# Expert weights gathered by indirect DMA on the Pool queue, with block reordering and reuse of a buffer that already holds the expert

A Trainium2 kernel in raw Bass for eight cores, reviewed for correctness before it was run.

## The reference

~~~python
import numpy as np
import jax
import jax.numpy as jnp
def _softmax(x, axis=-1):
    return jax.nn.softmax(x, axis=axis)
def _gelu(x):
    return jax.nn.gelu(x, approximate=True)
def _silu(x):
    return jax.nn.silu(x)
def _sigmoid(x):
    return jax.nn.sigmoid(x)
def _layernorm(x, axis=-1, eps=1e-5):
    m = jnp.mean(x, axis=axis, keepdims=True)
    v = jnp.var(x, axis=axis, keepdims=True)
    return (x - m) / jnp.sqrt(v + eps)
def _scatter_add(tgt, idx, src, axis=0):
    return tgt.at[idx].add(src)
def _segment_sum(src, seg, n):
    return jax.ops.segment_sum(src, seg, n)
kernel_name = 'mk_prb_d1_jaxref_1024_d5c7aa'
def setup_inputs(seed: int = 0):
    np.random.seed(seed)
    _w = jnp.asarray
    def _L0_attn_setup():
        import jax, jax.numpy as jnp
        import numpy as np
        B, S, D_IN, D_OUT, H = (4, 2048, 1024, 1024, 16)
        HD = D_OUT // H
        key = jax.random.key(seed)
        ks = jax.random.split(key, 6)
        s = 1.0 / np.sqrt(D_IN)
        return {'x': jax.random.normal(ks[0], (B, S, D_IN), dtype=jnp.float32), 'Wq': jax.random.uniform(ks[1], (D_IN, D_OUT), jnp.float32, -s, s), 'Wk': jax.random.uniform(ks[2], (D_IN, D_OUT), jnp.float32, -s, s), 'Wv': jax.random.uniform(ks[3], (D_IN, D_OUT), jnp.float32, -s, s), 'Wo': jax.random.uniform(ks[4], (D_OUT, D_OUT), jnp.float32, -s, s), 'bo': jax.random.uniform(ks[5], (D_OUT,), jnp.float32, -s, s)}
    _L0_attn_in = _L0_attn_setup()
    def _L0_ffn_setup():
        import jax, jax.numpy as jnp
        import numpy as np
        H = 1024
        I = 512
        E = 8
        K = 2
        SI = I * 2
        B, S = (2, 1024)
        def _mlp(x, gw, uw, dw):
            return jax.nn.silu(x @ gw.T) * (x @ uw.T) @ dw.T
        key = jax.random.key(seed)
        ks = jax.random.split(key, 9)
        s = 0.02
        return {'x': jax.random.normal(ks[0], (B, S, H), jnp.float32), 'gate_w': jax.random.normal(ks[1], (E, H), jnp.float32) * s, 'lb_bias': jnp.zeros((E,), jnp.float32), 'expert_gate_w': jax.random.normal(ks[2], (E, I, H), jnp.float32) * s, 'expert_up_w': jax.random.normal(ks[3], (E, I, H), jnp.float32) * s, 'expert_down_w': jax.random.normal(ks[4], (E, H, I), jnp.float32) * s, 'shared_gate_w': jax.random.normal(ks[5], (SI, H), jnp.float32) * s, 'shared_up_w': jax.random.normal(ks[6], (SI, H), jnp.float32) * s, 'shared_down_w': jax.random.normal(ks[7], (H, SI), jnp.float32) * s}
    _L0_ffn_in = _L0_ffn_setup()
    _d = {
        "L0_attn_x": _L0_attn_in["x"],
        "L0_attn_Wq": _L0_attn_in["Wq"],
        "L0_attn_Wk": _L0_attn_in["Wk"],
        "L0_attn_Wv": _L0_attn_in["Wv"],
        "L0_attn_Wo": _L0_attn_in["Wo"],
        "L0_attn_bo": _L0_attn_in["bo"],
        "L0_ffn_gate_w": _L0_ffn_in["gate_w"],
        "L0_ffn_lb_bias": _L0_ffn_in["lb_bias"],
        "L0_ffn_expert_gate_w": _L0_ffn_in["expert_gate_w"],
        "L0_ffn_expert_up_w": _L0_ffn_in["expert_up_w"],
        "L0_ffn_expert_down_w": _L0_ffn_in["expert_down_w"],
        "L0_ffn_shared_gate_w": _L0_ffn_in["shared_gate_w"],
        "L0_ffn_shared_up_w": _L0_ffn_in["shared_up_w"],
        "L0_ffn_shared_down_w": _L0_ffn_in["shared_down_w"],
    }
    _x0 = _d["L0_attn_x"]
    _d["L0_attn_x"] = jax.random.normal(jax.random.fold_in(jax.random.key(seed), 1), (2, 8192, 1024), dtype=_x0.dtype)
    del _x0
    return _d
def reference(L0_attn_x, L0_attn_Wq, L0_attn_Wk, L0_attn_Wv, L0_attn_Wo, L0_attn_bo, L0_ffn_gate_w, L0_ffn_lb_bias, L0_ffn_expert_gate_w, L0_ffn_expert_up_w, L0_ffn_expert_down_w, L0_ffn_shared_gate_w, L0_ffn_shared_up_w, L0_ffn_shared_down_w):
    def _L0_attn_ref(x, Wq, Wk, Wv, Wo, bo):
        import jax, jax.numpy as jnp
        import numpy as np
        B, S, D_IN, D_OUT, H = (4, 2048, 1024, 1024, 16)
        HD = D_OUT // H
        b, n, _ = x.shape
        q = (x @ Wq).reshape(b, n, H, HD).transpose(0, 2, 1, 3)
        k = (x @ Wk).reshape(b, n, H, HD).transpose(0, 2, 1, 3)
        v = (x @ Wv).reshape(b, n, H, HD).transpose(0, 2, 1, 3)
        scores = jnp.einsum('bhqd,bhkd->bhqk', q, k) / np.sqrt(HD).astype(np.float32)
        causal = jnp.tril(jnp.ones((n, n), dtype=bool))
        scores = jnp.where(causal, scores, -jnp.inf)
        attn = jax.nn.softmax(scores, axis=-1)
        ctx = jnp.einsum('bhqk,bhkd->bhqd', attn, v)
        ctx = ctx.transpose(0, 2, 1, 3).reshape(b, n, D_OUT)
        return ctx @ Wo + bo
    def _L0_ffn_ref(x, gate_w, lb_bias, expert_gate_w, expert_up_w, expert_down_w, shared_gate_w, shared_up_w, shared_down_w):
        import jax, jax.numpy as jnp
        import numpy as np
        H = 1024
        I = 512
        E = 8
        K = 2
        SI = I * 2
        B, S = (2, 1024)
        def _mlp(x, gw, uw, dw):
            return jax.nn.silu(x @ gw.T) * (x @ uw.T) @ dw.T
        b, s, h = x.shape
        xf = x.reshape(-1, h)
        logits = xf @ gate_w.T + lb_bias
        scores = jax.nn.sigmoid(logits.astype(jnp.float32))
        topw, topi = jax.lax.top_k(scores, K)
        topw = (topw / (topw.sum(-1, keepdims=True) + 1e-08)).astype(x.dtype)
        out = jnp.zeros_like(xf)
        for e in range(E):
            m = topi == e
            sel = m.any(axis=-1)
            cnt = m.sum()
            wmean = (topw * m).sum() / jnp.maximum(cnt, 1).astype(topw.dtype)
            y = _mlp(xf, expert_gate_w[e], expert_up_w[e], expert_down_w[e])
            out = out + jnp.where(sel[:, None], y * wmean, jnp.zeros((), x.dtype))
        out = out.reshape(b, s, h)
        out = out + _mlp(x, shared_gate_w, shared_up_w, shared_down_w)
        return out
    x = L0_attn_x
    xn = _layernorm(x, axis=-1)
    x = x + _L0_attn_ref(xn, L0_attn_Wq, L0_attn_Wk, L0_attn_Wv, L0_attn_Wo, L0_attn_bo) + _L0_ffn_ref(xn, L0_ffn_gate_w, L0_ffn_lb_bias, L0_ffn_expert_gate_w, L0_ffn_expert_up_w, L0_ffn_expert_down_w, L0_ffn_shared_gate_w, L0_ffn_shared_up_w, L0_ffn_shared_down_w)
    return x
~~~

## The kernel before

This version passed the check below.

Parts that the change does not touch are left out, as marked.

~~~python
import numpy as np
import concourse.bass as bass
import concourse.bacc as bacc
import concourse.mybir as mybir
from concourse.bass_utils import run_bass_kernel_spmd
from contextlib import ExitStack
F32 = mybir.dt.float32
BF16 = mybir.dt.bfloat16
I32 = mybir.dt.int32
U32 = mybir.dt.uint32
AF = mybir.ActivationFunctionType
ALU = mybir.AluOpType
AX = mybir.AxisListType
D = 1024
NH = 16
HD = 64
NE = 8
IE = 512
EXP_SHIFT = 2.0
LN_EPS = 1e-5
def units_of(g):
    units = [[(kt, 0, 0)] for kt in range(16 * g)]
# ... lines 23 to 25 left out
    units.append([(16 * g + 8, 256, 0)])
    return units
class SelfCount:
    def __init__(self, eng, sem):
# ... lines 30 to 37 left out
def build_nc(S=8192):
    T = S // 4
    PFX = S
    NKT = PFX // 128
    NQT = T // 128
    NQB = T // 512
    NCH = S // 512
    NCHO = T // 512
    NT = 2 * S // 128
    NBLK = (2 * T - NE) // 256 + NE
    WE = 24 * IE
    UNITS = [units_of(g) for g in range(NQB)]
    NU = [len(u) for u in UNITS]
    NUH = sum(NU)
    NGRP = 8 * NQB
    nc = bacc.Bacc("TRN2", target_bir_lowering=False,
                   dynamic_dma_scratch_size=16384)
    x_b = nc.dram_tensor("x_b", [NCH, 128, 8 * 512], F32, kind="ExternalInput")
    x_o = nc.dram_tensor("x_o", [NCH, 128, 8 * 512], F32, kind="ExternalInput")
    x_own = nc.dram_tensor("x_own", [T, D], F32, kind="ExternalInput")
    wq = nc.dram_tensor("wq", [128, 8 * D], F32, kind="ExternalInput")
    wk = nc.dram_tensor("wk", [128, 8 * D], F32, kind="ExternalInput")
    wv = nc.dram_tensor("wv", [128, 8 * D], F32, kind="ExternalInput")
    wo = nc.dram_tensor("wo", [128, 8 * D], F32, kind="ExternalInput")
    bo = nc.dram_tensor("bo", [1, D], F32, kind="ExternalInput")
    gwT = nc.dram_tensor("gwT", [128, 8 * NE], F32, kind="ExternalInput")
    lb = nc.dram_tensor("lb", [1, NE], F32, kind="ExternalInput")
    wexp = nc.dram_tensor("wexp", [NE, 128, WE], F32, kind="ExternalInput")
    sgwT = nc.dram_tensor("sgwT", [128, 8 * 2 * IE], F32, kind="ExternalInput")
    suwT = nc.dram_tensor("suwT", [128, 8 * 2 * IE], F32, kind="ExternalInput")
    sdwT = nc.dram_tensor("sdwT", [128, 8 * D], F32, kind="ExternalInput")
    msk = nc.dram_tensor("msk", [128, 32], F32, kind="ExternalInput")
    y = nc.dram_tensor("y", [T, D], F32, kind="ExternalOutput")
    k_spill = nc.dram_tensor("k_spill", [8, 128, PFX], BF16, kind="Internal")
    v_spill = nc.dram_tensor("v_spill", [8, 128, NKT * 128], BF16, kind="Internal")
    wbf = nc.dram_tensor("wbf", [NE, 128, WE], BF16, kind="Internal")
    xs = nc.dram_tensor("xs", [NBLK * 256, D], BF16, kind="Internal")
    ys = nc.dram_tensor("ys", [NBLK * 256, D], F32, kind="Internal")
    xsT_d = nc.dram_tensor("xsT_d", [NBLK, 128, 8 * 256], BF16, kind="Internal")
    r_spill = nc.dram_tensor("r_spill", [T, D], F32, kind="Internal")
    es = ExitStack()
    def sb(st, name, shape, dtype):
        return st.enter_context(nc.sbuf_tensor(name, shape, dtype))
    def ps(st, name, shape, dtype=F32):
        return st.enter_context(nc.psum_tensor(name, shape, dtype))
    def sem(name):
        return es.enter_context(nc.semaphore(name))
    ones_mat = sb(es, "ones_mat", [128, 128], BF16)
    ones_col_f = sb(es, "ones_col_f", [128, 1], F32)
    ones_row_f = sb(es, "ones_row_f", [1, 128], F32)
    ones_blk = sb(es, "ones_blk", [128, 32], BF16)
    sel_f = sb(es, "sel_f", [128, 128], F32)
    msk_sb = sb(es, "msk_sb", [128, 32], BF16)
    ones_row_bf = sb(es, "ones_row_bf", [1, 128], BF16)
    eps_col = sb(es, "eps_col", [128, 1], F32)
    lb_sb = sb(es, "lb_sb", [1, NE], F32)
    m1o = sb(es, "m1o", [128, NQT * NE], BF16)
    m2o = sb(es, "m2o", [128, NQT * NE], BF16)
    rs_o = sb(es, "rs_o", [128, NQT], F32)
    nm_o = sb(es, "nm_o", [128, NQT], F32)
    idx1 = sb(es, "idx1", [128, NQT], U32)
    idx2 = sb(es, "idx2", [128, NQT], U32)
    ebi = sb(es, "ebi", [1, NBLK], I32)
    coef1 = sb(es, "coef1", [128, NQT], F32)
    coef2 = sb(es, "coef2", [128, NQT], F32)
    ctmp = sb(es, "ctmp", [128, NQT * NE], F32)
    sc_row = sb(es, "sc_row", [1, 16], F32)
    wmean_row = sb(es, "wmean_row", [1, NE], F32)
    xn_own = sb(es, "xn_own", [128, 8 * T], BF16)
    QW = 8 * T + 8 * D
    qw = sb(es, "qw", [128, QW], BF16)
    q_sb = qw[:, 0:8 * T]
    wq_sb = qw[:, 8 * T:QW]
    with ExitStack() as m:
        wk_sb = sb(m, "wk_sb", [128, 8 * D], BF16)
        wv_sb = sb(m, "wv_sb", [128, 8 * D], BF16)
        xch = [sb(m, f"xch{i}", [128, 8 * 512], BF16) for i in range(2)]
        xoth = [wq_sb[:, i * 4096:(i + 1) * 4096] for i in range(2)]
        x2 = [sb(m, f"x2{i}", [128, 4 * 512], BF16) for i in range(2)]
        xc = [sb(m, f"xc{i}", [128, 1024], F32) for i in range(2)]
        xnp = [sb(m, f"xnp{i}", [128, 8 * 512], BF16) for i in range(2)]
# ... lines 119 to 124 left out
        iot = sb(m, "iot", [128, 40], F32)
        iop = sb(m, "iop", [128, 1], F32)
        sel_m = sb(m, "sel_m", [128, 128], F32)
        sel_q = sb(m, "sel_q", [128, 128], F32)
        csb = sb(m, "csb", [128, NE], F32)
        lbb = sb(m, "lbb", [128, NE], F32)
        st_sb = sb(m, "st_sb", [128, 512], F32)
        nm_sb = sb(m, "nm_sb", [128, 512], F32)
        var_sb = sb(m, "var_sb", [128, 512], F32)
        rs_sb = sb(m, "rs_sb", [128, 512], F32)
        stt = sb(m, "stt", [128, NT * 10], F32)
        trd = sb(m, "trd", [128, NT], F32)
        zer = sb(m, "zer", [128, D], BF16)
        desc8 = sb(m, "desc8", [128, NE], F32)
        thr8 = sb(m, "thr8", [128, NE], F32)
        lt64 = sb(m, "lt64", [128, NE * NE], F32)
        t64 = sb(m, "t64", [128, NE * NE], F32)
        iotj = sb(m, "iotj", [128, 128], F32)
        tri = sb(m, "tri", [128, 128], BF16)
        biot = sb(m, "biot", [1, NBLK], F32)
        ebm = sb(m, "ebm", [1, NBLK * NE], F32)
        ebf = sb(m, "ebf", [1, NBLK], F32)
        mmo = sb(m, "mmo", [128, NQT * NE], BF16)
        nb8 = sb(m, "nb8", [128, NE], F32)
        cum8 = sb(m, "cum8", [128, NE], F32)
        off8 = sb(m, "off8", [128, NE], F32)
        tnm = sb(m, "tnm", [128, NT], F32)
        tvar = sb(m, "tvar", [128, NT], F32)
        trs = sb(m, "trs", [128, NT], F32)
        tr1 = sb(m, "tr1", [128, NT], F32)
        tr2 = sb(m, "tr2", [128, NT], F32)
        wsum = sb(m, "wsum", [128, 16], F32)
        lgt = xc[0]
        sgt = xc[1]
        m1t = x2[0][:, 0:NT * NE]
        m2t = x2[1][:, 0:NT * NE]
        pos = nm_sb[:, 0:NQT * NE]
        tot = nm_sb[:, NQT * NE:2 * NQT * NE]
        pk = nm_sb[:, 2 * NQT * NE:2 * NQT * NE + 2 * NQT]
        rs_t = nm_sb[:, 288:288 + 4 * NQT]
# ... lines 165 to 171 left out
        psV = [ps(m, f"psV{i}", [128, 512]) for i in range(2)]
    cw = sb(es, "cw", [128, 8 * T + 8 * D], BF16)
    ctxT = cw[:, 0:8 * T]
    wo_sb = cw[:, 8 * T:8 * T + 8 * D]
# ... lines 176 to 189 left out
    with ExitStack() as m:
        wgu = [qw[:, i * 16 * IE:(i + 1) * 16 * IE] for i in range(2)]
        wdn = [qw[:, (32 + 8 * i) * IE:(40 + 8 * i) * IE] for i in range(2)]
        sgw = cw[:, 0:8 * 2 * IE]
# ... lines 194 to 250 left out
    s_cumc = sem("s_cumc")
    s_idx = sem("s_idx")
    s_xf = [sem(f"s_xf{i}") for i in range(2)]
    s_xt = sem("s_xt")
# ... lines 255 to 257 left out
    s_xsd = sem("s_xsd")
    s_wbf = sem("s_wbf")
    s_ring = [sem(f"s_ring{i}") for i in range(2)]
    s_smm = sem("s_smm")
# ... lines 262 to 274 left out
    s_r = sem("s_r")
    s_wmb = sem("s_wmb")
    s_coef = sem("s_coef")
    s_wgu = [sem(f"s_wgu{i}") for i in range(2)]
    s_wdn = [sem(f"s_wdn{i}") for i in range(2)]
    s_xsT = [sem(f"s_xsT{i}") for i in range(2)]
    s_gu = sem("s_gu")
    s_silu = sem("s_silu")
    s_h = sem("s_h")
    s_d = sem("s_d")
    s_ya = sem("s_ya")
    s_yv = sem("s_yv")
    s_yst = [sem(f"s_yst{i}") for i in range(4)]
    s_shw = sem("s_shw")
    s_shd = sem("s_shd")
    s_gat = [sem(f"s_gat{i}") for i in range(2)]
    s_c1 = sem("s_c1")
    s_c2 = sem("s_c2")
    pieces = []
    for tb in range(NCHO // 2):
        pieces += [("gu", tb, ic) for ic in range(8)] + [("d", tb, j) for j in range(4)]
    def beside(b):
        at, of = max(b - 4, 0), NBLK - 4
        return pieces[len(pieces) * at // of:len(pieces) * (at + 1) // of] if b >= 4 else []
    def slot(k):
        return k % 7 if k < NQT else (k - NQT) % 3
    def used(k):
        return sum(1 for i in range(k + 1) if slot(i) == slot(k))
    gu_order = [("r", 0, 0), ("r", 0, 1)]
    d_order = []
    for b in range(NBLK):
        if b + 1 < NBLK:
            gu_order += [("r", b + 1, 0), ("r", b + 1, 1)]
        gu_order += [("s", tb, i) for kind, tb, i in beside(b) if kind == "gu"]
        d_order += [("s", tb, i) for kind, tb, i in beside(b) if kind == "d"]
        d_order += [("r", b, 0), ("r", b, 1)]
    gu_order += [("s", tb, ic) for tb in range(NCHO // 2, NCHO) for ic in range(8)]
    d_order += [("s", tb, j) for tb in range(NCHO // 2, NCHO) for j in range(4)]
    gu_at = {item: n for n, item in enumerate(gu_order)}
    d_at = {item: n for n, item in enumerate(d_order)}
    def at_of(idx):
        ci = idx // 2
        if idx % 2 == 0:
            return max(2 * ci - 1, 0)
        return min(2 * ci + 2, 2 * NCH - 1)
    def own_loads(ci):
        return 16 * (ci // 2 + ci % 2)
    def unit0(q):
        return (q // NQB) * NUH + sum(NU[:q % NQB])
    def masked0(q, u):
        return 9 * q + u - (NU[q % NQB] - 9)
    def pool_program(g):
        def load_x(ci):
# ... lines 328 to 378 left out
        g.iota(iotj[:, :], [[1, 128]], channel_multiplier=0,
               allow_small_or_imprecise_dtypes=True).then_inc(s_const, 1)
        g.iota(biot[:, :], [[1, NBLK]], channel_multiplier=0,
               allow_small_or_imprecise_dtypes=True).then_inc(s_const, 1)
        g.wait_ge(s_const, 21)
        for row, half in ((0, 0), (32, 1), (64, 0), (96, 1)):
            g.memset(sel_f[row:row + 1, half * 64:half * 64 + 64], 1.0).then_inc(s_const, 1)
        g.wait_ge(s_const, 25)
        for ci in range(NCH):
# ... lines 388 to 397 left out
                g.wait_ge(s_strip, at_of(2 * ci + 1) + 1)
                load_half(wq_sb, wq, ci % 2, s_wq)
        g.wait_ge(s_vev, 8 * NCH)
        g.wait_ge(s_idx, 3)
        g.wait_ge(s_kst[0], 16 * NCH)
        g.wait_ge(s_kst[1], 16 * NCH)
        g.wait_ge(s_vst[0], 16 * NCH)
        g.wait_ge(s_vst[1], 16 * NCH)
        load_half(wo_sb, wo, 0, s_wo)
        load_half(wo_sb, wo, 1, s_wo)
        g.wait_ge(s_zero, 16 * (NCH - 1))
        def scatter(tt):
            g.wait_ge(s_xt, tt + 1)
            for idx in (idx1, idx2):
                g.indirect_dma_start(
                    out=xs[:, :], out_offset=bass.IndirectOffsetOnAxis(ap=idx[:, tt:tt + 1], axis=0),
                    in_=xt[tt % 3], in_offset=None).then_inc(s_scat[tt % 3], 16)
        def round_weights(half):
            at = half * 64 * WE
            g.dma_start(out=bass.AP(wbf, at, [[WE, 64], [2048, 6], [1, 2048]]),
                        in_=bass.AP(wexp, at, [[WE, 64], [2048, 6], [1, 2048]])
                        ).then_inc(s_wbf, 16)
        for q in range(NGRP):
            for u in range(NU[q % NQB] - 9, NU[q % NQB]):
                n = unit0(q) + u
                at = 8 * T + (n % 5) * 1024
                g.wait_ge(s_exp, n + 1)
                unit = UNITS[q % NQB][u]
                if len(unit) == 1:
                    own = bass.AP(qw, at, [[QW, 128], [512, 2], [1, 32]])
                    by = bass.AP(msk_sb, 0, [[32, 128], [0, 2], [1, 32]])
                else:
                    own = bass.AP(qw, at, [[QW, 128], [512, 2], [unit[1][2], 2], [1, 32]])
                    by = bass.AP(msk_sb, 0, [[32, 128], [0, 2], [0, 2], [1, 32]])
                g.tensor_tensor(own, own, by, ALU.mult).then_inc(s_msk, 1)
            if 2 <= q < NQT + 2:
                scatter(q - 2)
            if q < 2 * NE:
                round_weights(q)
        g.wait_ge(s_pav, 8 * NUH)
        g.wait_ge(s_ctx, NGRP)
        g.dma_start(out=bo_sb[:, :], in_=bo[:, :]).then_inc(s_bo, 16)
        g.wait_ge(s_o, 2 * NQT)
        for dst, src in ((sgw, sgwT), (suw, suwT), (sdw, sdwT)):
            g.dma_start(out=dst, in_=src[:, :]).then_inc(s_shw, 16)
        for i in range(4):
            g.wait_ge(s_yst[i], 16 * len(range(i, 2 * NBLK, 4)))
        for i in range(3, 7):
            g.wait_ge(s_xst3[i], 16 * len(range(i, NQT, 7)))
        for tt in range(NQT):
            if tt >= 2:
                g.wait_ge(s_c1, tt - 1)
                g.wait_ge(s_c2, tt - 1)
            for k, idx in enumerate((idx1, idx2)):
                g.indirect_dma_start(
                    out=gat[2 * (tt % 2) + k][:, :], out_offset=None, in_=ys[:, :],
                    in_offset=bass.IndirectOffsetOnAxis(ap=idx[:, tt:tt + 1], axis=0)
                    ).then_inc(s_gat[tt % 2], 16)
    def pe_program(t):
        def strips(idx):
            ci, other = idx // 2, idx % 2
            n = at_of(idx)
            src = xoth[ci % 2] if other else xch[ci % 2]
            def sums(half):
                for dc in range(4 * half, 4 * half + 4):
                    at = 32 * (dc % 4)
                    t.matmul(psSt[at:at + 32, :], stat_w[:, dc * 32:(dc + 1) * 32],
                             src[:, dc * 512:(dc + 1) * 512], start=(dc < 4), stop=False,
                             tile_position=(0, at), skip_group_check=True)
            def sums_of_squares(half):
                t.wait_ge(s_sq, 2 * n + half + 1)
                for dc in range(4 * half, 4 * half + 4):
                    at = 32 * (dc % 4)
                    ins = t.matmul(psSt[at:at + 32, :], sq_w[:, :],
                                   x2[half][:, (dc % 4) * 512:(dc % 4 + 1) * 512],
                                   start=False, stop=(half == 1),
                                   tile_position=(0, at), skip_group_check=True)
                return ins
            if idx == 0:
                t.wait_ge(s_x0[0], 16)
# ... lines 478 to 698 left out
        def gate_up(b):
            w = b % 2
            t.wait_ge(s_wgu[w], 16 * (b // 2 + 1))
            t.wait_ge(s_xsT[w], 16 * (b // 2 + 1))
            for pair in range(2):
# ... lines 704 to 707 left out
                for dst, at in ((psGx[n % 2], 0), (psUx[n % 2], 8 * IE)):
                    for half in range(2):
                        ic = 2 * pair + half
                        for dc in range(8):
                            col = at + dc * IE + ic * 128
                            ins = t.matmul(dst[:, half * 256:half * 256 + 256],
                                           wgu[w][:, col:col + 128],
                                           xsT[w][:, dc * 256:(dc + 1) * 256],
                                           start=(dc == 0), stop=(dc == 7))
                ins.then_inc(s_gu, 1)
        def down_free(d, hc):
            if d == 0:
# ... lines 720 to 729 left out
        def down(b):
            w = b % 2
            t.wait_ge(s_wdn[w], 16 * (b // 2 + 1))
            t.wait_ge(s_h, gu_at[("r", b, 1)] + 1)
            for j in range(2):
                for hc in range(2):
                    down_free(d_at[("r", b, j)], hc)
                    for ic in range(4):
                        ins = t.matmul(psD[hc][:, :],
                                       h_sb[w][:, ic * 256 + j * 128: ic * 256 + j * 128 + 128],
                                       wdn[w][:, ic * D + hc * 512: ic * D + hc * 512 + 512],
                                       start=(ic == 0), stop=(ic == 3))
                    ins.then_inc(s_d, 1)
        def shared_gate_up(tb, ic):
            n = gu_at[("s", tb, ic)]
            t.wait_ge(s_silu, n - 1)
            t.wait_ge(s_h, n - 1)
            for dst, w in ((psGx[n % 2], sgw), (psUx[n % 2], suw)):
                for dc in range(8):
                    ins = t.matmul(dst[:, :],
                                   w[:, dc * 2 * IE + ic * 128: dc * 2 * IE + ic * 128 + 128],
                                   xn_own[:, dc * T + tb * 512: dc * T + tb * 512 + 512],
                                   start=(dc == 0), stop=(dc == 7))
            ins.then_inc(s_gu, 1)
        def shared_down(tb, j):
            t.wait_ge(s_h, gu_at[("s", tb, 7)] + 1)
            for hc in range(2):
                down_free(d_at[("s", tb, j)], hc)
                for ic in range(8):
                    ins = t.matmul(psD[hc][:, :],
                                   hs_sb[tb % 2][:, ic * 512 + j * 128: ic * 512 + j * 128 + 128],
                                   sdw[:, ic * D + hc * 512: ic * D + hc * 512 + 512],
                                   start=(ic == 0), stop=(ic == 7))
                ins.then_inc(s_d, 1)
        gate_up(0)
        for b in range(NBLK):
# ... lines 766 to 781 left out
    def act_program(a):
# ... lines 783 to 879 left out
        def silu(n):
            gb = n % 2
            a.wait_ge(s_gu, n + 1)
            if n >= 2:
                a.wait_ge(s_h, n - 1)
            a.activation(sg_buf[gb][:, :], psGx[gb][:, :], AF.Silu).then_inc(s_silu, 1)
        def left_half(b, j):
            n = 2 * b + j
            a.wait_ge(s_d, 2 * d_at[("r", b, j)] + 1)
            if n >= 4:
                a.wait_ge(s_yst[n % 4], 16 * (n // 4))
            a.copy(ysb[n % 4][:, 0:512], psD[0][:, :]).then_inc(s_ya, 1)
        silu(0)
        silu(1)
# ... lines 894 to 904 left out
    def dve_program(v):
# ... lines 906 to 926 left out
        def normalise(ci):
# ... lines 928 to 941 left out
            for p in range(4):
# ... lines 943 to 947 left out
                v.tensor_tensor(
                    xnp[ci % 2][:, p * 1024:(p + 1) * 1024].rearrange("p (c w) -> p c w", c=2),
                    xc[p % 2].ap().rearrange("p (c w) -> p c w", c=2),
                    bass.AP(rs_sb, 0, [[512, 128], [0, 2], [1, 512]]),
                    ALU.mult).then_inc(s_xn, 1)
            if ci:
                token_copy(2 * ci - 1)
# ... lines 955 to 973 left out
        v.scalar_tensor_tensor(tvar[:, :], col(1), 1.0 / D, tr1[:, :],
                               ALU.mult, ALU.subtract).then_inc(s_rvar, 1)
        v.wait_ge(s_csb, 2)
        v.wait_ge(s_rstd, 1)
# ... lines 978 to 987 left out
        rt.settle()
        v.tensor_tensor(grid(lgt), grid(lgt), one_row(lbb), ALU.add).then_inc(s_lg, 1)
        def first_of(mask):
            rt.inc(v.tensor_tensor(grid(lgt), grid(mask), one_row(desc8), ALU.mult))
# ... lines 992 to 1015 left out
        rt.settle()
        v.tensor_tensor(trd[:, :], tr1[:, :], tr2[:, :], ALU.add).then_inc(s_ws, 1)
        v.wait_ge(s_ws, 1)
        rt.inc(v.tensor_scalar(trd[:, :], trd[:, :], 1e-8, None, ALU.add))
# ... lines 1020 to 1027 left out
        rt.inc(v.tensor_tensor(bass.AP(stt, 0, [[NT * 10, 128], [NE, NT], [1, NE]]),
                               grid(m2t), by_expert(tr2), ALU.mult))
        rt.settle()
        rt.inc(v.tensor_tensor(lgt[:, :], lgt[:, :], stt[:, 0:NT * NE], ALU.add))
        rt.settle()
        rt.inc(v.reduce_sum(wsum[:, 0:8], bass.AP(lgt, 0, [[NT * NE, 128], [1, NE], [NE, NT]]),
                            axis=AX.X))
        v.reduce_sum(wsum[:, 8:16], bass.AP(sgt, 0, [[NT * NE, 128], [1, NE], [NE, NT]]),
                     axis=AX.X).then_inc(s_ws, 1)
        rt.settle()
        dp = SelfCount(v, s_disp)
        dp.inc(v.tensor_scalar(tri[:, :], iotj[:, :], iop[:, :], None, ALU.is_gt))
        dp.inc(v.tensor_scalar(lt64[:, :], lt64[:, :], 0.0, None, ALU.is_lt))
        v.wait_ge(s_mm, 256)
        v.tensor_tensor(mmo[:, :], m1o[:, :], m2o[:, :], ALU.add).then_inc(s_mmo, 1)
        dp.inc(v.memset(base[:, 0:NE], 0.0))
        v.wait_ge(s_cum, 1)
        v.tensor_copy(pos, psTt[:, 0:NQT * NE]).then_inc(s_cumc, 1)
        v.tensor_copy(tot, psM1[:, 0:NQT * NE]).then_inc(s_cumc, 1)
        v.wait_ge(s_cumc, 2)
        for tt in range(NQT):
            dp.settle()
            dp.inc(v.tensor_tensor(base[:, (tt + 1) * NE:(tt + 2) * NE],
                                   base[:, tt * NE:(tt + 1) * NE],
                                   tot[:, tt * NE:(tt + 1) * NE], ALU.add))
        dp.settle()
        square = t64.ap().rearrange("p (a b) -> p a b", a=NE)
        dp.inc(v.tensor_tensor(square, bass.AP(rs_sb, NQT * NE, [[512, 128], [1, NE], [0, NE]]),
                               bass.AP(thr8, 0, [[NE, 128], [0, NE], [1, NE]]), ALU.is_gt))
        dp.inc(v.tensor_tensor(pos, pos, base[:, 0:NQT * NE], ALU.add))
        dp.settle()
        dp.inc(v.reduce_sum(nb8[:, :], square, axis=AX.X))
        dp.settle()
        dp.inc(v.tensor_tensor(square, lt64.ap().rearrange("p (a b) -> p a b", a=NE),
                               bass.AP(nb8, 0, [[NE, 128], [0, NE], [1, NE]]), ALU.mult))
        dp.settle()
        dp.inc(v.reduce_sum(cum8[:, :], square, axis=AX.X))
        dp.settle()
        dp.inc(v.tensor_scalar(off8[:, :], cum8[:, :], 256.0, None, ALU.mult))
        dp.inc(v.tensor_tensor(nb8[:, :], nb8[:, :], cum8[:, :], ALU.add))
        dp.settle()
        per_tile = pos.rearrange("p (t e) -> p t e", e=NE)
        dp.inc(v.tensor_tensor(per_tile, per_tile,
                               bass.AP(off8, 0, [[NE, 128], [0, NQT], [1, NE]]), ALU.add))
        dp.inc(v.tensor_tensor(ebm.ap().rearrange("p (b e) -> p b e", e=NE),
                               bass.AP(biot, 0, [[NBLK, 1], [1, NBLK], [0, NE]]),
                               bass.AP(nb8, 0, [[NE, 1], [0, NBLK], [1, NE]]), ALU.is_ge))
        dp.settle()
        dp.inc(v.tensor_tensor(tot, m1o[:, :], pos, ALU.mult))
        dp.inc(v.tensor_tensor(pos, m2o[:, :], pos, ALU.mult))
        dp.inc(v.reduce_sum(ebf[:, :], ebm.ap().rearrange("p (b e) -> p b e", e=NE), axis=AX.X))
        dp.settle()
        dp.inc(v.reduce_sum(pk[:, 0:NQT], tot.rearrange("p (t e) -> p t e", e=NE), axis=AX.X))
        dp.inc(v.reduce_sum(pk[:, NQT:2 * NQT], per_tile, axis=AX.X))
        dp.inc(v.tensor_scalar(ebf[:, :], ebf[:, :], float(NE - 1), float(128 * WE),
                               ALU.min, ALU.mult))
        dp.settle()
        v.tensor_copy(idx1[:, :], pk[:, 0:NQT]).then_inc(s_idx, 1)
        v.tensor_copy(idx2[:, :], pk[:, NQT:2 * NQT]).then_inc(s_idx, 1)
        v.tensor_copy(ebi[:, :], ebf[:, :]).then_inc(s_idx, 1)
        v.wait_ge(s_sc, 1)
        v.tensor_copy(sc_row[:, :], psM2[0:1, 0:16]).then_inc(s_wmean, 1)
        v.wait_ge(s_wmean, 1)
        v.tensor_scalar(sc_row[:, 8:16], sc_row[:, 8:16], 1.0, None,
                        ALU.max).then_inc(s_wmean, 1)
        v.wait_ge(s_wmean, 2)
        v.reciprocal(sc_row[:, 8:16], sc_row[:, 8:16]).then_inc(s_wmean, 1)
        v.wait_ge(s_wmean, 3)
        v.tensor_tensor(wmean_row[:, :], sc_row[:, 0:8], sc_row[:, 8:16],
                        ALU.mult).then_inc(s_wmean, 1)
        for q in range(NGRP):
            hp, g = q // NQB, q % NQB
            rows = 64 if g == 0 else 128
            v.wait_ge(s_grp, q + 1)
            if q:
                v.wait_ge(s_lb, q)
            v.tensor_copy(l_sb[0:rows, :], psL[q % 2][0:rows, :]).then_inc(s_lc, 1)
            v.wait_ge(s_lb, q + 1)
# ... lines 1106 to 1109 left out
            v.tensor_tensor(ctxT[:, hp * T + g * 512: hp * T + g * 512 + 512],
                            psO[q % 2][:, :], rl_sb[:, :], ALU.mult).then_inc(s_ctx, 1)
            if 1 <= q <= NQT:
                tt = q - 1
# ... lines 1114 to 1117 left out
                v.tensor_scalar(xt[tt % 3], xf[tt % 2][:, :], rs_o[:, tt:tt + 1],
                                nm_o[:, tt:tt + 1], ALU.mult, ALU.add).then_inc(s_xt, 1)
        for n in range(NQT * 2):
            tt, hc = n // 2, n % 2
# ... lines 1122 to 1124 left out
            half = xr[slot(tt)][:, hc * 512:hc * 512 + 512]
            v.tensor_tensor(half, psY[hc][:, :], half, ALU.add).then_inc(s_r, 1)
        v.wait_ge(s_wmb, 1)
        tokens = ctmp.ap().rearrange("p (t e) -> p t e", e=NE)
        for k, (mask, coef) in enumerate(((m1o, coef1), (m2o, coef2))):
            if k:
                v.wait_ge(s_coef, 2)
            v.tensor_tensor(tokens, mask.ap().rearrange("p (t e) -> p t e", e=NE),
                            bass.AP(psWM, 0, [[NE, 128], [0, NQT], [1, NE]]),
                            ALU.mult).then_inc(s_coef, 1)
            v.wait_ge(s_coef, 2 * k + 1)
            v.reduce_sum(coef[:, :], tokens, axis=AX.X).then_inc(s_coef, 1)
        def hidden(n, dst):
            v.wait_ge(s_silu, n + 1)
            v.tensor_tensor(dst, psUx[n % 2][:, :], sg_buf[n % 2][:, :],
                            ALU.mult).then_inc(s_h, 1)
        def expert_hidden(b):
            for pair in range(2):
                if b >= 2 and pair == 0:
                    v.wait_ge(s_d, 2 * d_at[("r", b - 2, 1)] + 2)
                hidden(gu_at[("r", b, pair)], h_sb[b % 2][:, pair * 512:pair * 512 + 512])
        def right_half(b, j):
            n = 2 * b + j
            v.wait_ge(s_d, 2 * d_at[("r", b, j)] + 2)
            if n >= 4:
                v.wait_ge(s_yst[n % 4], 16 * (n // 4))
            v.tensor_copy(ysb[n % 4][:, 512:1024], psD[1][:, :]).then_inc(s_yv, 1)
        def shared_hidden(tb, ic):
            if tb >= 2 and ic == 0:
                v.wait_ge(s_d, 2 * d_at[("s", tb - 2, 3)] + 2)
            hidden(gu_at[("s", tb, ic)], hs_sb[tb % 2][:, ic * 512:(ic + 1) * 512])
        def shared_add(tb, j):
# ... lines 1157 to 1159 left out
            for hc in range(2):
                v.wait_ge(s_d, 2 * d_at[("s", tb, j)] + hc + 1)
                half = xr[slot(k)][:, hc * 512:hc * 512 + 512]
                v.tensor_tensor(half, psD[hc][:, :], half, ALU.add).then_inc(s_shd, 1)
        expert_hidden(0)
        for b in range(NBLK):
# ... lines 1166 to 1174 left out
        HT = NQT // 2
        def choices(tt):
# ... lines 1177 to 1179 left out
            v.scalar_tensor_tensor(xr[slot(k)][:, :], gat[2 * (tt % 2)][:, :], coef1[:, tt:tt + 1],
                                   xr[slot(k)][:, :], ALU.mult, ALU.add).then_inc(s_c1, 1)
            v.wait_ge(s_c1, tt + 1)
            v.scalar_tensor_tensor(xr[slot(k)][:, :], gat[2 * (tt % 2) + 1][:, :],
                                   coef2[:, tt:tt + 1],
                                   xr[slot(k)][:, :], ALU.mult, ALU.add).then_inc(s_c2, 1)
        v.wait_ge(s_coef, 4)
        tail = [(tb, ic) for tb in range(NCHO // 2, NCHO) for ic in range(8)]
# ... lines 1188 to 1191 left out
        for tt in range(HT, NQT):
# ... lines 1193 to 1195 left out
            for hc in range(2):
                v.wait_ge(s_d, 2 * d_at[("s", tt // 4, tt % 4)] + hc + 1)
                half = xr[slot(k)][:, hc * 512:hc * 512 + 512]
                v.tensor_tensor(half, psD[hc][:, :], half, ALU.add).then_inc(s_shd, 1)
    def sp_program(sy):
        for ci in range(NCH):
# ... lines 1202 to 1249 left out
        sy.wait_ge(s_sc, 1)
        sy.wait_ge(s_idx, 3)
        sy.wait_ge(s_wmean, 1)
        load_pair(1)
# ... lines 1254 to 1259 left out
        for i in range(3):
            sy.wait_ge(s_scat[i], 32 * len(range(i, NQT, 3)))
        for b in range(NBLK):
            if b:
                sy.wait_ge(s_xsd, 16 * b)
            sy.dma_start(out=xst.rearrange("p (c t) -> p c t", c=8),
                         in_=xs[b * 256:(b + 1) * 256, :], transpose=True).then_inc(s_xst, 16)
            sy.wait_ge(s_xst, 16 * (b + 1))
            sy.dma_start(out=bass.AP(xsT_d, b * 128 * 2048, [[2048, 128], [1, 2048]]),
                         in_=xst).then_inc(s_xsd, 16)
            if b == NBLK // 4:
                load_pair(6)
            if b == 5 * NBLK // 8:
                load_pair(7)
        sy.wait_ge(s_pav, 8 * NUH)
        sy.wait_ge(s_ctx, NGRP)
        def tile_from(k):
            i = slot(k)
            if used(k) > 1:
                sy.wait_ge(s_xst3[i], 16 * (used(k) - 1))
            if k < NQT:
                src = x_own[k * 128:(k + 1) * 128, :]
            else:
                if k < NQT + HT:
                    tt, last = k - NQT, k - NQT
                else:
                    tt = k - NQT - HT
                    last = NQT + tt if tt < HT else tt
                sy.wait_ge(s_xst3[slot(last)], 16 * used(last))
                src = r_spill[tt * 128:(tt + 1) * 128, :]
            sy.dma_start(out=xr[i][:, :], in_=src).then_inc(s_xl[i], 16)
        HT = NQT // 2
        for k in range(7):
            tile_from(k)
        sy.wait_ge(s_wbf, 16 * 2 * NE)
        sy.wait_ge(s_xsd, 16 * NBLK)
        sp_g = sy.alloc_register("sp_g")
        sp_d = sy.alloc_register("sp_d")
        def load_gate_up(b):
            w = b % 2
            sy.reg_load(sp_g, ebi[0:1, b:b + 1])
            if b >= 2:
                sy.wait_ge(s_gu, gu_at[("r", b - 2, 1)] + 1)
            sy.dma_start(out=wgu[w], in_=bass.AP(wbf, sp_g, [[WE, 128], [1, 16 * IE]])
                         ).then_inc(s_wgu[w], 16)
            sy.dma_start(out=xsT[w][:, :],
                         in_=bass.AP(xsT_d, b * 128 * 2048, [[2048, 128], [1, 2048]])
                         ).then_inc(s_xsT[w], 16)
        def load_down(b):
            w = b % 2
            sy.reg_load(sp_d, ebi[0:1, b:b + 1])
            sy.reg_alu(sp_d, sp_d, 16 * IE, ALU.add)
            if b >= 2:
                sy.wait_ge(s_d, 2 * d_at[("r", b - 2, 1)] + 2)
            sy.dma_start(out=wdn[w], in_=bass.AP(wbf, sp_d, [[WE, 128], [1, 8 * IE]])
                         ).then_inc(s_wdn[w], 16)
        load_gate_up(0)
        load_down(0)
        load_gate_up(1)
        for tt in range(NQT):
            sy.wait_ge(s_r, 2 * (tt + 1))
            sy.dma_start(out=r_spill[tt * 128:(tt + 1) * 128, :], in_=xr[slot(tt)][:, :]
                         ).then_inc(s_xst3[slot(tt)], 16)
            if tt + 7 < NQT:
                tile_from(tt + 7)
        for k in range(NQT, NQT + 3):
            tile_from(k)
        def store_shared(tt):
            k = NQT + tt
            sy.wait_ge(s_shd, 2 * (tt + 1))
            sy.dma_start(out=r_spill[tt * 128:(tt + 1) * 128, :], in_=xr[slot(k)][:, :]
                         ).then_inc(s_xst3[slot(k)], 16)
            tile_from(k + 3)
        def store_outputs(b):
            for n in (2 * b, 2 * b + 1):
                sy.wait_ge(s_ya, n + 1)
                sy.wait_ge(s_yv, n + 1)
                sy.dma_start(out=ys[n * 128:(n + 1) * 128, :], in_=ysb[n % 4][:, :]
                             ).then_inc(s_yst[n % 4], 16)
        for b in range(NBLK):
            if b + 2 < NBLK:
                load_gate_up(b + 2)
            if b + 1 < NBLK:
                load_down(b + 1)
            for kind, tb, i in beside(b):
                if kind == "d":
                    store_shared(tb * 4 + i)
            store_outputs(b)
        for tt in range(NQT):
            k = NQT + HT + tt
            if tt < HT:
                sy.wait_ge(s_c2, tt + 1)
            else:
                sy.wait_ge(s_shd, 2 * (tt + 1))
            sy.dma_start(out=y[tt * 128:(tt + 1) * 128, :], in_=xr[slot(k)][:, :]
                         ).then_inc(s_xst3[slot(k)], 16)
            if tt + 3 < NQT:
                tile_from(k + 3)
        for k in range(2 * NQT + HT - 3, 2 * NQT + HT):
            sy.wait_ge(s_xst3[slot(k)], 16 * used(k))
    with es, nc.Block() as block:
        @block.tensor
        def _(t):
# ... lines 1363 to 1375 left out
    nc.compile()
    return nc
def own_rows(p, S):
    return (np.arange(S // 128)[:, None] * 128 + 32 * p + np.arange(32)[None, :]).reshape(-1)
def make_in_maps(inputs):
    x = np.asarray(inputs["L0_attn_x"], np.float32)
    B, S, _ = x.shape
    gw = np.asarray(inputs["L0_ffn_gate_w"], np.float32)
    parts = []
    for name, width in (("L0_ffn_expert_gate_w", IE), ("L0_ffn_expert_up_w", IE),
                        ("L0_ffn_expert_down_w", D)):
        w = np.asarray(inputs[name], np.float32).transpose(0, 2, 1)
# ... lines 1388 to 1421 left out
def kernel(**inputs):
    x = np.asarray(inputs["L0_attn_x"])
    B, S, _ = x.shape
# ... lines 1425 to 1432 left out
~~~

## The change

The change moves the loads of the expert weights from register-addressed SP transfers to Pool indirect gathers, driven by a per-partition row index `widx`. The bf16 weights are split into `wgu_d` and `wdn_d`, so that one index column addresses both. Blocks are visited through `block_of`, so each of the two buffers walks consecutive blocks. Where a block has the same expert as its predecessor, 4096 is added to the index; every row is then out of bounds and the load moves nothing. SP keeps the activations and the stores, and its reload of residual tiles moves to block 4.

~~~diff
--- before.py
+++ after.py
@@ -69,9 +69,10 @@
     msk = nc.dram_tensor("msk", [128, 32], F32, kind="ExternalInput")
     y = nc.dram_tensor("y", [T, D], F32, kind="ExternalOutput")
     k_spill = nc.dram_tensor("k_spill", [8, 128, PFX], BF16, kind="Internal")
     v_spill = nc.dram_tensor("v_spill", [8, 128, NKT * 128], BF16, kind="Internal")
-    wbf = nc.dram_tensor("wbf", [NE, 128, WE], BF16, kind="Internal")
+    wgu_d = nc.dram_tensor("wgu_d", [NE * 128, 16 * IE], BF16, kind="Internal")
+    wdn_d = nc.dram_tensor("wdn_d", [NE * 128, 8 * IE], BF16, kind="Internal")
     xs = nc.dram_tensor("xs", [NBLK * 256, D], BF16, kind="Internal")
     ys = nc.dram_tensor("ys", [NBLK * 256, D], F32, kind="Internal")
     xsT_d = nc.dram_tensor("xsT_d", [NBLK, 128, 8 * 256], BF16, kind="Internal")
     r_spill = nc.dram_tensor("r_spill", [T, D], F32, kind="Internal")
@@ -96,9 +97,9 @@
     rs_o = sb(es, "rs_o", [128, NQT], F32)
     nm_o = sb(es, "nm_o", [128, NQT], F32)
     idx1 = sb(es, "idx1", [128, NQT], U32)
     idx2 = sb(es, "idx2", [128, NQT], U32)
-    ebi = sb(es, "ebi", [1, NBLK], I32)
+    widx = sb(es, "widx", [128, NBLK], U32)
     coef1 = sb(es, "coef1", [128, NQT], F32)
     coef2 = sb(es, "coef2", [128, NQT], F32)
     ctmp = sb(es, "ctmp", [128, NQT * NE], F32)
     sc_row = sb(es, "sc_row", [1, 16], F32)
@@ -140,11 +141,12 @@
         lt64 = sb(m, "lt64", [128, NE * NE], F32)
         t64 = sb(m, "t64", [128, NE * NE], F32)
         iotj = sb(m, "iotj", [128, 128], F32)
         tri = sb(m, "tri", [128, 128], BF16)
-        biot = sb(m, "biot", [1, NBLK], F32)
-        ebm = sb(m, "ebm", [1, NBLK * NE], F32)
-        ebf = sb(m, "ebf", [1, NBLK], F32)
+        biot = sb(m, "biot", [128, NBLK], F32)
+        ebm = sb(m, "ebm", [128, NBLK * NE], F32)
+        ebf = sb(m, "ebf", [128, NBLK], F32)
+        same = sb(m, "same", [128, NBLK], F32)
         mmo = sb(m, "mmo", [128, NQT * NE], BF16)
         nb8 = sb(m, "nb8", [128, NE], F32)
         cum8 = sb(m, "cum8", [128, NE], F32)
         off8 = sb(m, "off8", [128, NE], F32)
@@ -289,8 +291,11 @@
     s_shd = sem("s_shd")
     s_gat = [sem(f"s_gat{i}") for i in range(2)]
     s_c1 = sem("s_c1")
     s_c2 = sem("s_c2")
+    NEV = (NBLK + 1) // 2
+    def block_of(b):
+        return b // 2 + NEV * (b % 2)
     pieces = []
     for tb in range(NCHO // 2):
         pieces += [("gu", tb, ic) for ic in range(8)] + [("d", tb, j) for j in range(4)]
     def beside(b):
@@ -412,11 +417,14 @@
                 g.indirect_dma_start(
                     out=xs[:, :], out_offset=bass.IndirectOffsetOnAxis(ap=idx[:, tt:tt + 1], axis=0),
                     in_=xt[tt % 3], in_offset=None).then_inc(s_scat[tt % 3], 16)
         def round_weights(half):
-            at = half * 64 * WE
-            g.dma_start(out=bass.AP(wbf, at, [[WE, 64], [2048, 6], [1, 2048]]),
-                        in_=bass.AP(wexp, at, [[WE, 64], [2048, 6], [1, 2048]])
+            row = half * 64
+            g.dma_start(out=bass.AP(wgu_d, row * 16 * IE, [[16 * IE, 64], [2048, 4], [1, 2048]]),
+                        in_=bass.AP(wexp, row * WE, [[WE, 64], [2048, 4], [1, 2048]])
+                        ).then_inc(s_wbf, 16)
+            g.dma_start(out=bass.AP(wdn_d, row * 8 * IE, [[8 * IE, 64], [2048, 2], [1, 2048]]),
+                        in_=bass.AP(wexp, row * WE + 16 * IE, [[WE, 64], [2048, 2], [1, 2048]])
                         ).then_inc(s_wbf, 16)
         for q in range(NGRP):
             for u in range(NU[q % NQB] - 9, NU[q % NQB]):
                 n = unit0(q) + u
@@ -436,11 +444,34 @@
                 round_weights(q)
         g.wait_ge(s_pav, 8 * NUH)
         g.wait_ge(s_ctx, NGRP)
         g.dma_start(out=bo_sb[:, :], in_=bo[:, :]).then_inc(s_bo, 16)
+        def load_gate_up(b):
+            s = block_of(b)
+            if b >= 2:
+                g.wait_ge(s_gu, gu_at[("r", b - 2, 1)] + 1)
+            g.indirect_dma_start(
+                out=wgu[b % 2], out_offset=None, in_=wgu_d[:, :],
+                in_offset=bass.IndirectOffsetOnAxis(ap=widx[:, s:s + 1], axis=0),
+                bounds_check=NE * 128 - 1, oob_is_err=False).then_inc(s_wgu[b % 2], 16)
+        def load_down(b):
+            s = block_of(b)
+            if b >= 2:
+                g.wait_ge(s_d, 2 * d_at[("r", b - 2, 1)] + 2)
+            g.indirect_dma_start(
+                out=wdn[b % 2], out_offset=None, in_=wdn_d[:, :],
+                in_offset=bass.IndirectOffsetOnAxis(ap=widx[:, s:s + 1], axis=0),
+                bounds_check=NE * 128 - 1, oob_is_err=False).then_inc(s_wdn[b % 2], 16)
+        g.wait_ge(s_wbf, 16 * 4 * NE)
+        for b in range(2):
+            load_gate_up(b)
+            load_down(b)
         g.wait_ge(s_o, 2 * NQT)
         for dst, src in ((sgw, sgwT), (suw, suwT), (sdw, sdwT)):
             g.dma_start(out=dst, in_=src[:, :]).then_inc(s_shw, 16)
+        for b in range(2, NBLK):
+            load_gate_up(b)
+            load_down(b)
         for i in range(4):
             g.wait_ge(s_yst[i], 16 * len(range(i, 2 * NBLK, 4)))
         for i in range(3, 7):
             g.wait_ge(s_xst3[i], 16 * len(range(i, NQT, 7)))
@@ -1069,23 +1100,31 @@
         per_tile = pos.rearrange("p (t e) -> p t e", e=NE)
         dp.inc(v.tensor_tensor(per_tile, per_tile,
                                bass.AP(off8, 0, [[NE, 128], [0, NQT], [1, NE]]), ALU.add))
         dp.inc(v.tensor_tensor(ebm.ap().rearrange("p (b e) -> p b e", e=NE),
-                               bass.AP(biot, 0, [[NBLK, 1], [1, NBLK], [0, NE]]),
-                               bass.AP(nb8, 0, [[NE, 1], [0, NBLK], [1, NE]]), ALU.is_ge))
+                               bass.AP(biot, 0, [[NBLK, 128], [1, NBLK], [0, NE]]),
+                               bass.AP(nb8, 0, [[NE, 128], [0, NBLK], [1, NE]]), ALU.is_ge))
         dp.settle()
         dp.inc(v.tensor_tensor(tot, m1o[:, :], pos, ALU.mult))
         dp.inc(v.tensor_tensor(pos, m2o[:, :], pos, ALU.mult))
         dp.inc(v.reduce_sum(ebf[:, :], ebm.ap().rearrange("p (b e) -> p b e", e=NE), axis=AX.X))
         dp.settle()
         dp.inc(v.reduce_sum(pk[:, 0:NQT], tot.rearrange("p (t e) -> p t e", e=NE), axis=AX.X))
         dp.inc(v.reduce_sum(pk[:, NQT:2 * NQT], per_tile, axis=AX.X))
-        dp.inc(v.tensor_scalar(ebf[:, :], ebf[:, :], float(NE - 1), float(128 * WE),
-                               ALU.min, ALU.mult))
+        dp.inc(v.tensor_scalar(ebf[:, :], ebf[:, :], float(NE - 1), 128.0, ALU.min, ALU.mult))
+        dp.settle()
+        dp.inc(v.tensor_tensor(same[:, 1:NBLK], ebf[:, 1:NBLK], ebf[:, 0:NBLK - 1], ALU.is_equal))
+        dp.inc(v.memset(same[:, 0:1], 0.0))
+        dp.settle()
+        dp.inc(v.memset(same[:, NEV:NEV + 1], 0.0))
+        dp.inc(v.tensor_scalar(ebf[:, :], ebf[:, :], iop[:, :], None, ALU.add))
+        dp.settle()
+        dp.inc(v.scalar_tensor_tensor(ebf[:, :], same[:, :], 4096.0, ebf[:, :],
+                                      ALU.mult, ALU.add))
         dp.settle()
         v.tensor_copy(idx1[:, :], pk[:, 0:NQT]).then_inc(s_idx, 1)
         v.tensor_copy(idx2[:, :], pk[:, NQT:2 * NQT]).then_inc(s_idx, 1)
-        v.tensor_copy(ebi[:, :], ebf[:, :]).then_inc(s_idx, 1)
+        v.tensor_copy(widx[:, :], ebf[:, :]).then_inc(s_idx, 1)
         v.wait_ge(s_sc, 1)
         v.tensor_copy(sc_row[:, :], psM2[0:1, 0:16]).then_inc(s_wmean, 1)
         v.wait_ge(s_wmean, 1)
         v.tensor_scalar(sc_row[:, 8:16], sc_row[:, 8:16], 1.0, None,
@@ -1290,41 +1329,24 @@
             sy.dma_start(out=xr[i][:, :], in_=src).then_inc(s_xl[i], 16)
         HT = NQT // 2
         for k in range(7):
             tile_from(k)
-        sy.wait_ge(s_wbf, 16 * 2 * NE)
         sy.wait_ge(s_xsd, 16 * NBLK)
-        sp_g = sy.alloc_register("sp_g")
-        sp_d = sy.alloc_register("sp_d")
-        def load_gate_up(b):
+        def load_inputs(b):
             w = b % 2
-            sy.reg_load(sp_g, ebi[0:1, b:b + 1])
             if b >= 2:
                 sy.wait_ge(s_gu, gu_at[("r", b - 2, 1)] + 1)
-            sy.dma_start(out=wgu[w], in_=bass.AP(wbf, sp_g, [[WE, 128], [1, 16 * IE]])
-                         ).then_inc(s_wgu[w], 16)
             sy.dma_start(out=xsT[w][:, :],
-                         in_=bass.AP(xsT_d, b * 128 * 2048, [[2048, 128], [1, 2048]])
+                         in_=bass.AP(xsT_d, block_of(b) * 128 * 2048, [[2048, 128], [1, 2048]])
                          ).then_inc(s_xsT[w], 16)
-        def load_down(b):
-            w = b % 2
-            sy.reg_load(sp_d, ebi[0:1, b:b + 1])
-            sy.reg_alu(sp_d, sp_d, 16 * IE, ALU.add)
-            if b >= 2:
-                sy.wait_ge(s_d, 2 * d_at[("r", b - 2, 1)] + 2)
-            sy.dma_start(out=wdn[w], in_=bass.AP(wbf, sp_d, [[WE, 128], [1, 8 * IE]])
-                         ).then_inc(s_wdn[w], 16)
-        load_gate_up(0)
-        load_down(0)
-        load_gate_up(1)
+        load_inputs(0)
+        load_inputs(1)
         for tt in range(NQT):
             sy.wait_ge(s_r, 2 * (tt + 1))
             sy.dma_start(out=r_spill[tt * 128:(tt + 1) * 128, :], in_=xr[slot(tt)][:, :]
                          ).then_inc(s_xst3[slot(tt)], 16)
             if tt + 7 < NQT:
                 tile_from(tt + 7)
-        for k in range(NQT, NQT + 3):
-            tile_from(k)
         def store_shared(tt):
             k = NQT + tt
             sy.wait_ge(s_shd, 2 * (tt + 1))
             sy.dma_start(out=r_spill[tt * 128:(tt + 1) * 128, :], in_=xr[slot(k)][:, :]
@@ -1333,15 +1355,17 @@
         def store_outputs(b):
             for n in (2 * b, 2 * b + 1):
                 sy.wait_ge(s_ya, n + 1)
                 sy.wait_ge(s_yv, n + 1)
-                sy.dma_start(out=ys[n * 128:(n + 1) * 128, :], in_=ysb[n % 4][:, :]
+                row = block_of(b) * 256 + (n % 2) * 128
+                sy.dma_start(out=ys[row:row + 128, :], in_=ysb[n % 4][:, :]
                              ).then_inc(s_yst[n % 4], 16)
         for b in range(NBLK):
             if b + 2 < NBLK:
-                load_gate_up(b + 2)
-            if b + 1 < NBLK:
-                load_down(b + 1)
+                load_inputs(b + 2)
+            if b == 4:
+                for k in range(NQT, NQT + 3):
+                    tile_from(k)
             for kind, tb, i in beside(b):
                 if kind == "d":
                     store_shared(tb * 4 + i)
             store_outputs(b)
~~~

## The check

The check is the build for the chip, then a run in the instruction-level simulator with its race detector on. The run must end, and the outputs must be finite and agree with the reference within bounds. The ways it can end:

A. it passes
B. a data race: two accesses to the same memory (SBUF, PSUM or DRAM) that nothing orders, a PSUM bank conflict among them
C. a semaphore race: a wait that different increments can meet, or an increment or clear that is not ordered with a wait and can change what the wait sees
D. deadlock or hang: instructions wait on each other for ever, whether the build finds the cycle, the simulator stops, or the run times out
E. NaN or inf turns up in an output or on the way
F. wrong values: finite, but they differ from the reference by more than the check allows
G. a read of memory that was never written or still holds another tile's data, or an access out of bounds
H. the build refuses the kernel: no space, an operand or instruction that the hardware rules do not allow, or a check of the builder such as low-precision accumulation
I. the chip stops the program with an error

## The review, before the run

Sizes: T = 2048, NQT = 16, NBLK = 23, NEV = 12, NGRP = 32, QW = 24576.

**Reuse of `qw` (highest risk).** `wgu` takes `qw` columns 0–16383, `wdn[0]` takes 16384–20479 and `wdn[1]` takes 20480–24575. Together they cover all of `qw`.
- Previously SP wrote them after `sy.wait_ge(s_xsd, 16 * NBLK)`. That followed the scatters, every transpose into `xst` and every store out of it.
- Now Pool issues the loads for b = 0 and 1 after `s_pav`, `s_ctx` and `s_wbf` only. Only b ≥ 2 sits behind `s_o`.
- Q reads, ring reads and mask multiplies are covered by `s_pav`.
- The last scatters reading `xt` are covered indirectly. SP waits for `s_scat` before the transpose loop, and `load_pair(7)` at b = 14 feeds the attention that raises `s_pav`.
- Transposes b = 15–22 come after `load_pair(7)`. Nothing visible in attention depends on them, and Pool never waits on `s_xst` or `s_xsd`.

The question is where `xst` lives; its declaration is not shown. It is used as a bare view (`xst.rearrange`, `in_=xst`), like `xt`, so it is probably a slice of a larger tensor.

The Trainium skill's SBUF page leaves about 208 KiB per partition after descriptor scratch. The persistent tensors with `qw` and `cw` take about 131 KiB. Two K/V pairs (64 KiB), `xf` (8 KiB), `l_sb` and `rl_sb` (likely 4 KiB) nearly fill the rest, so a 4 KiB `xst` hardly fits.

The exp ring uses `n % 5` slots of 1024, which leaves `qw` columns 21504–24575: exactly three `xt` tiles. That space is free for `xst` once the `s_scat` waits pass. `load_down(1)` writes 20480–24575, over it. A slice in retired Q columns would collide with `wgu` instead.

In time the transposes probably finish long before attention does. However, no semaphore chain carries that to Pool, and SP and Pool DMAs have no queue order between them. This place deserves the least trust.

**Index arithmetic.** `nb8`, `thr8` and the totals are valid on all 128 partitions, since `off8` already relied on that. `biot` is now an iota on every partition. `tri` implies `iop` = p. Valid rows end at 7·128+127 = 1023, which equals the bound; skipped rows start at 4096. All values are exact in fp32. `same[0]` and `same[12]` are cleared, so each buffer's first load is real. `settle` separates each dependent step.

**Block order.** Even b visits 0–11 and odd b visits 12–22, a permutation. `xsT_d` and `ys` both use `block_of`, so the token indices stay valid.

**Weight split.** 4·2048 = 8192 and 2·2048 = 4096 columns, with source offset 16·IE for the down part. Sixteen calls make 32 DMAs, or 512 increments, matching `16 * 4 * NE`.

**Semaphores and reuse.** Each `s_wgu` and `s_wdn` slot has one load in flight. Loads for b ≥ 2 wait on the `s_gu` and `s_d` counts of b−2. Pool had already waited `s_idx` ≥ 3, which covers `widx`.

**Deadlock.** `load_down(b)` waits for `down(b-2)`. That needs at most `gate_up(b-1)`, whose load was issued earlier. The first shared down piece is at b = 11, well after the moved `tile_from` at b = 4. No cycle found.

**Uninitialised reads and build.** A skipped row leaves earlier weights in place; this relies on `oob_is_err=False` dropping rows while still completing the semaphore. SBUF grows by only about 92 bytes per partition. A gather into a view is ordinary.

**Numerics.** The same bf16 weights and matmuls are used.

Chances: A 31%, B 54%, C 2%, D 3%, E 1%, F 3%, G 2%, H 3%, I 1%.

Forecast: B.

## The result

The version failed with a data race.

~~~text
RaceCondition: Single-core race (core 0)
WRITE(qw) without proper synchronization with prior op READ(qw) that updates s_xsd to 368, but this WRITE only waited on s_xsd >= 240. Both are SDMA packets (numbered per (queue, engine) ring, over the whole run, in the order their producers registered them): prior is packets on HWDGE queue of SP (qSPDynamicHW) engines 0,1,2,3,4,5,6,7,8,9,10,11,12,13,14,15 (#172 on engine 0); current is packets on SWDGE queue 0 (qPoolDynamic) engines 0,1,2,3,4,5,6,7,8,9,10,11,12,13,14,15 (#112 on engine 0): different DMA queues, and nothing but a waited semaphore orders packets across queues. Remedy: wait the  [cut]
Prior Instruction I-24524 :  SP DMACopy wait:S[s_xst]>=368 out=[dt.bfloat16@xsT_d_set+5767168:[[2048, 128], [1, 2048]]] in=[dt.bfloat16@qw_set+21504:[[24576, 128], [1, 2048]]] queue=qSPDynamicHW mode=Copy oob_is_err=True cce_op=AluOpType.bypass single_packet=False ant_dge_precooked=True  update:S[s_xsd]+=16
Current Instruction I-23901 :  PL DMACopy out=[dt.bfloat16@qw_set+20480:[[24576, 128], [1, 4096]]] in=[dt.bfloat16@wdn_d_set:[[4096, 1024], [1, 4096]], dt.uint32@widx_set+12:[[23, 128], [1, 1]], R[Pool_val_1023_23899]] queue=qPoolDynamic mode=Copy oob_is_err=False cce_op=AluOpType.bypass single_packet=False ant_dge_precooked=False  update:S[s_wdn1]+=16
~~~

## The repair

A later version passed the same check. Against the failing version:

~~~diff
--- before.py
+++ after.py
@@ -456,26 +456,29 @@
         def load_down(b):
             s = block_of(b)
             if b >= 2:
                 g.wait_ge(s_d, 2 * d_at[("r", b - 2, 1)] + 2)
             g.indirect_dma_start(
                 out=wdn[b % 2], out_offset=None, in_=wdn_d[:, :],
                 in_offset=bass.IndirectOffsetOnAxis(ap=widx[:, s:s + 1], axis=0),
                 bounds_check=NE * 128 - 1, oob_is_err=False).then_inc(s_wdn[b % 2], 16)
         g.wait_ge(s_wbf, 16 * 4 * NE)
+        g.wait_ge(s_xsd, 16 * NBLK)
         for b in range(2):
             load_gate_up(b)
             load_down(b)
         g.wait_ge(s_o, 2 * NQT)
         for dst, src in ((sgw, sgwT), (suw, suwT), (sdw, sdwT)):
             g.dma_start(out=dst, in_=src[:, :]).then_inc(s_shw, 16)
+        load_gate_up(2)
         for b in range(2, NBLK):
-            load_gate_up(b)
+            if b + 1 < NBLK:
+                load_gate_up(b + 1)
             load_down(b)
         for i in range(4):
             g.wait_ge(s_yst[i], 16 * len(range(i, 2 * NBLK, 4)))
         for i in range(3, 7):
             g.wait_ge(s_xst3[i], 16 * len(range(i, NQT, 7)))
         for tt in range(NQT):
             if tt >= 2:
                 g.wait_ge(s_c1, tt - 1)
                 g.wait_ge(s_c2, tt - 1)
~~~

## Which parts matter

Each of these was run through the same check:

- only the part of the repair at lines 465 to 465 (from `for b in range(2):`) of the failing version: passed the check
- only the part of the repair at lines 471 to 472 (from `for b in range(2, NBLK):`) of the failing version: failed with a data race, as before

## Why

The fault is in `pool_program`. Before `load_gate_up` and `load_down` for b = 0 and 1, Pool waits for `s_pav`, `s_ctx` and `g.wait_ge(s_wbf, 16 * 4 * NE)`. None of these waits covers the last uses of `xst`.

**What the message names.** Both parties can be counted out from the code.
- The prior instruction writes `xsT_d` at 5767168 = 22 · 128 · 2048. It is the store of block b = 22, the last of the 23 in SP's transpose loop. It waits for `s_xst` ≥ 368 = 16 · 23 and raises `s_xsd` to 368.
- It reads 2048 columns at `qw` + 21504, so `xst` occupies `qw` columns 21504–23551. The declaration of `xst` is left out above; the message supplies the address.
- The current instruction writes 4096 columns at `qw` + 20480 and raises `s_wdn1`. That is `wdn[1]`, which starts at (32 + 8) · 512 = 20480.
- Its index column is `widx` + 12. `block_of(1)` is 0 + 12 · 1 = 12, so this is `load_down(1)`.

The write covers all of `xst`.

**How the order was lost.** In the earlier version SP issued these loads after `sy.wait_ge(s_xsd, 16 * NBLK)`, which waits for all 23 stores. The change left that wait in `sp_program`, where it still protects `load_inputs`, and moved the weight loads to Pool without it.

The checker credits Pool with `s_xsd` ≥ 240 = 16 · 15, that is, the stores of blocks 0–14. `load_pair(7)` is issued at b = 5 · 23 // 8 = 14, directly after the block 14 store. The number would fit a chain through that load, the attention and `s_pav`, if something orders that load behind the block 14 store; SP's own visible wait before the load reaches only `s_xsd` ≥ 224. The lines that carry the chain are left out, so this derivation is not settled.

Blocks 15–22 come after `load_pair(7)` in SP's order, and nothing Pool waited for follows from them. The two DMAs sit on different queues, so no queue order helps.

Only `load_down(1)` among the first four loads overlaps `xst`. `wgu` takes columns 0–16383 and `wdn[0]` takes 16384–20479. Later writes to `wdn[1]` wait on `s_d` of an earlier odd block. That block's `gate_up` waits on `s_xsT`, which SP issues after its own `s_xsd` wait.

**The repair.** The line `g.wait_ge(s_xsd, 16 * NBLK)` ahead of `for b in range(2):` removes the fault. Run alone, that part passed the check. It is a cure and not a silencing: `s_xsd` at 368 means every store has finished reading `xst`. Each store itself waited for its transpose, so no transpose can still be writing there.

The other part issues `load_gate_up(2)` ahead of the loop and then `load_gate_up(b + 1)` ahead of `load_down(b)`. Run alone, it failed with a data race as before. It changes the order in which Pool issues the gate and up loads and the down loads from b = 2 on, and has nothing to do with this fault.

A narrower form would place the same wait directly before `load_down(1)` only. Not run.

The evidence does not show whether the two accesses overlapped in simulated time. The message reports missing order, not corrupted data.

## On a chip

Harm is possible on a chip: weights could land in `xst` before a late store has read it, or a late transpose could overwrite part of `wdn[1]`, giving wrong values without an error. This rests on the code and on the Trainium skill's page "DMA: Bandwidth & Descriptors", which says that only a completion semaphore orders DMAs. Whether the timing would ever bring the two together is not shown, since eight short transposes have much attention work in which to finish.

## The review in hindsight

The review forecast B and named the right place. The deciding step was to ask what the old issue point had guaranteed: "Previously SP wrote them after `sy.wait_ge(s_xsd, 16 * NBLK)`." It then traced how far Pool's new waits reach and found that blocks 15–22 follow `load_pair(7)`. It concluded: "Nothing visible in attention depends on them, and Pool never waits on `s_xst` or `s_xsd`."

The declaration of `xst` was not available, so its location had to be inferred. The SBUF budget and the end of the exp ring at column 21504 pointed to the tail of `qw`, and to `load_down(1)` as the overlapping write. The message confirms both: `xst` begins at `qw` + 21504 and the write begins at `qw` + 20480.

The remark on timing, that the transposes probably finish long before, was rightly kept apart from the question of order. The checks of index arithmetic, block order and semaphore totals agree with the run in which the wait alone passed.

## What to carry to other kernels

When a transfer moves from one engine's program to another's, list every wait that stood before it in the old program and find each one, or a chain that implies it, in the new one. A wait left behind on the old engine does not by itself protect the moved transfer. Sharing a DMA queue is no substitute for a waited completion semaphore when a DMA reads what an earlier DMA writes, and different queues give no order at all. For a buffer carved from a shared tensor, work out the column ranges of all its tenants, and count how far an indirect chain really reaches: here it reached 15 of 23 blocks.
